# A change to a kernel

A Trainium2 kernel in Tile for eight cores. Each change is traced through the code before it is run; then its result is given, and at the end why.

## The inputs

From the reference program:

~~~python
kernel_name = 'mk_audio_tower_d2_tok_audfeat4096_r4_3700bc'
~~~

The reference program's inputs, by name, type and shape, before any split over the cores:

~~~text
x: bfloat16 [16, 64, 2048]
L0_tok_conv_in_w: bfloat16 [128, 64, 7]
L0_tok_dw_w: bfloat16 [128, 1, 5]
L0_tok_dw_b: bfloat16 [128]
L0_tok_pw_w: bfloat16 [128, 128, 1]
L0_tok_gn1_w: bfloat16 [128]
L0_tok_gn1_b: bfloat16 [128]
L0_tok_gn2_w: bfloat16 [128]
L0_tok_gn2_b: bfloat16 [128]
L0_attn_Wq: bfloat16 [4096, 1024]
L0_attn_Wk: bfloat16 [1024, 1024]
L0_attn_Wv: bfloat16 [1024, 1024]
L0_attn_Wo: bfloat16 [1024, 4096]
L0_ffn_route_w: bfloat16 [8, 1024]
L0_ffn_A: bfloat16 [8, 16, 1024]
L0_ffn_Bw: bfloat16 [8, 1024, 16]
L1_ffn_W: bfloat16 [1024, 1024]
L1_ffn_b: bfloat16 [1024]
L1_ffn_Wq: bfloat16 [256, 1024]
L1_ffn_Wk: bfloat16 [256, 1024]
L1_ffn_A: bfloat16 [8, 16, 1024]
L1_ffn_Bm: bfloat16 [8, 1024, 16]
~~~

## The kernel

This version passes the check below.

~~~python
import ml_dtypes
import numpy as np
import concourse.bass as bass
import concourse.tile as tile
from concourse import mybir
F32 = mybir.dt.float32
BF = mybir.dt.bfloat16
I32 = mybir.dt.int32
U32 = mybir.dt.uint32
ALU = mybir.AluOpType
ACT = mybir.ActivationFunctionType
AX = mybir.AxisListType
GROUPS = [list(range(8))]
ALL = ("core_a", "core_b", "hbm")
EPS = 1e-5
RSQRT_MAGIC = 520030195.48
RSQRT_C0 = (0.5 * 0.5 ** (1.0 / 3.0)) ** (1.0 / 3.0)
D = 1024
def input_shard_spec():
    return {
        "x": (ALL, None, None),
        "L0_attn_Wq": (ALL, None),
        "L0_attn_Wk": (ALL, None),
        "L0_attn_Wv": (ALL, None),
        "L0_attn_Wo": (None, ALL),
        "L0_ffn_A": (ALL, None, None),
        "L0_ffn_Bw": (None, ALL, None),
        "L1_ffn_W": (ALL, None),
        "L1_ffn_Wq": (ALL, None),
        "L1_ffn_Wk": (ALL, None),
        "L1_ffn_A": (ALL, None, None),
        "L1_ffn_Bm": (None, ALL, None),
    }
def _consts():
    bf = ml_dtypes.bfloat16
    t = np.arange(128, dtype=np.float64)
    inv = 1.0 / 500000.0 ** (np.arange(0, 128, 2, dtype=np.float64) / 128)
    ang = np.concatenate([inv, inv])[:, None] * t[None, :]
    rot = np.zeros((128, 128))
    for d in range(64):
        rot[d, d + 64] = -1.0
        rot[d + 64, d] = 1.0
    sq = np.concatenate([np.eye(128), rot.T, -rot.T, np.cos(ang), np.sin(ang)], axis=1)
    n = np.arange(D)
    f = np.arange(512)
    th = 2 * np.pi * ((n[:, None] * f[None, :]) % D) / D
    fc, fs = np.cos(th), np.sin(th)
    fs[:, 0] = (-1.0) ** n
    fwd = np.concatenate([fc, fs], axis=1).reshape(8, 128, D).transpose(1, 0, 2).reshape(128, 8 * D)
    inv_c = fc.T * (2.0 / D)
    inv_c[0] /= 2.0
    inv_c = inv_c.reshape(4, 128, D).transpose(1, 0, 2).reshape(128, 4 * D)
    nyq = (((-1.0) ** n) - 1.0)[None, :] / D
    return sq.astype(bf), fwd.astype(bf), inv_c.astype(bf), nyq.astype(bf)
def kernel(tc, ins, outs):
    nc = tc.nc
    out = outs[0]
    sq_np, fwd_np, inv_np, nyq_np = _consts()
    sq_d = nc.inline_tensor(sq_np, name="c_sq")
    fwd_d = nc.inline_tensor(fwd_np, name="c_fwd")
    inv_d = nc.inline_tensor(inv_np, name="c_inv")
    nyq_d = nc.inline_tensor(nyq_np, name="c_nyq")
    zd = [nc.dram_tensor(f"zd{b}", [128 * 2048, 1], BF) for b in range(2)]
    with (
        tc.sbuf_pool(name="const", bufs=1) as cp,
        tc.sbuf_pool(name="big", bufs=1) as big,
        tc.sbuf_pool(name="src", bufs=1) as sp,
        tc.sbuf_pool(name="keep", bufs=1) as kp,
        tc.sbuf_pool(name="small", bufs=4) as sm,
        tc.psum_pool(name="ps", bufs=6) as pm,
        tc.psum_pool(name="pt", bufs=2) as pt,
    ):
        def psum():
            return pm.tile([128, 512], F32, name="m", tag="m")
        def psum_t():
            return pt.tile([128, 1024], BF, name="t", tag="t")
        def rsqrt(v, neg_var=False):
            ve = sm.tile([128, 1], F32, name="ve")
            z = sm.tile([128, 1], F32, name="z")
            t = sm.tile([128, 1], F32, name="tt")
            if neg_var:
                nc.vector.tensor_scalar(ve[:], v, 0.0, EPS, ALU.min, ALU.subtract)
            else:
                nc.vector.tensor_scalar(ve[:], v, -1.0, EPS, ALU.mult, ALU.subtract)
            nc.vector.tensor_scalar(z[:].bitcast(I32), ve[:].bitcast(I32), -0.5, RSQRT_MAGIC, ALU.mult, ALU.add)
            c = RSQRT_C0
            for _ in range(2):
                nc.vector.scalar_tensor_tensor(t[:], z[:], ve[:], z[:], ALU.mult, ALU.mult)
                nc.vector.scalar_tensor_tensor(z[:], t[:], 3.0 * c * c, z[:], ALU.add, ALU.mult)
                c = 2.0 * c ** 3
            return z
        def stats(chunks):
            st = sm.tile([128, 4, 6], F32, name="st")
            for i, c in enumerate(chunks):
                nc.vector.bn_stats(st[:, i, :], c)
            mv = sm.tile([128, 2], F32, name="mv")
            nc.vector.bn_aggr(mv[:], st[:, : len(chunks), :].rearrange("p a b -> p (a b)"))
            return mv
        def layernorm(h, xn):
            mv = stats([h[:, 0:512], h[:, 512:1024]])
            r = rsqrt(mv[:, 1:2])
            nc.vector.tensor_scalar(xn, h, mv[:, 0:1], r[:], ALU.subtract, ALU.mult)
        def transpose8(xn, dst3):
            p = psum_t()
            for k in range(8):
                nc.tensor.transpose(p[:, k * 128:(k + 1) * 128], xn[:, k * 128:(k + 1) * 128], ident)
            nc.scalar.copy(dst3, p[:].rearrange("p (k t) -> p k t", k=8))
        x2t = kp.tile([128, 2, 2056], BF, name="x2t", tag="x2")
        nc.vector.memset(x2t[:, :, 0:4], 0.0)
        nc.vector.memset(x2t[:, :, 2048:2056], 0.0)
        warm = cp.tile([1, 2], F32, name="warm")
        nc.vector.memset(warm[:], 0.0)
        csq = cp.tile([128, 640], BF, name="csq")
        nc.sync.dma_start(csq[:], sq_d[:, :])
        wc = kp.tile([128, 64, 7], BF, name="wc", tag="qb", bufs=2)
        nc.scalar.dma_start(wc[:], ins["L0_tok_conv_in_w"][:, :, :])
        kvraw = kp.tile([128, 2, 1024], BF, name="kvraw", tag="v")
        nc.sync.dma_start(x2t[0:64, 0, 3:2051], ins["x"][0, :, :])
        nc.scalar.dma_start(x2t[64:128, 0, 2:2050], ins["x"][0, :, :])
        nc.sync.dma_start(kvraw[:, 0, :], ins["L0_attn_Wk"][:, :])
        nc.scalar.dma_start(kvraw[:, 1, :], ins["L0_attn_Wv"][:, :])
        nc.sync.dma_start(x2t[0:64, 1, 3:2051], ins["x"][1, :, :])
        nc.scalar.dma_start(x2t[64:128, 1, 2:2050], ins["x"][1, :, :])
        ident = csq[:, 0:128]
        rotT = csq[:, 128:256]
        nrotT = csq[:, 256:384]
        cosT = csq[:, 384:512]
        sinT = csq[:, 512:640]
        prm = cp.tile([128, 10], BF, name="prm")
        nc.gpsimd.dma_start(prm[:, 0:5], ins["L0_tok_dw_w"][:, 0, :])
        for i, nm in enumerate(["dw_b", "gn1_w", "gn1_b", "gn2_w", "gn2_b"]):
            nc.gpsimd.dma_start(prm[:, 5 + i:6 + i], ins[f"L0_tok_{nm}"][:].rearrange("(p o) -> p o", o=1))
        pw = kp.tile([128, 128], BF, name="pw")
        nc.scalar.dma_start(pw[:], ins["L0_tok_pw_w"][:, :, 0])
        oT0 = sp.tile([128, 8192 // 2], BF, name="oT0", tag="oT0")
        qraw = oT0[:].rearrange("p (a f) -> p a f", a=4)
        for i in range(2):
            nc.sync.dma_start(qraw[:, 2 * i:2 * i + 2, :], ins["L0_attn_Wq"][i * 256:(i + 1) * 256, :].rearrange("(a p) f -> p a f", p=128))
        bw_raw = kp.tile([128, 2, 8, 16], BF, name="bw_raw")
        for i, nm in enumerate(["L0_ffn_Bw", "L1_ffn_Bm"]):
            nc.scalar.dma_start(bw_raw[:, i, :, :], ins[nm].rearrange("e o r -> o e r"))
        oraw = []
        for j in range(2):
            t = kp.tile([128, 4, 512], BF, name=f"oraw{j}", tag=f"h{j}")
            nc.sync.dma_start(t[:], ins["L0_attn_Wo"][j * 512:(j + 1) * 512, :].rearrange("(c p) d -> p c d", p=128))
            oraw.append(t)
        wraw = kp.tile([128, 1024], BF, name="wraw", tag="xn", bufs=2)
        nc.sync.dma_start(wraw[:], ins["L1_ffn_W"][:, :])
        fraw = kp.tile([128, 1024], BF, name="fraw", tag="xn", bufs=2)
        nc.sync.dma_start(fraw[0:32, :], ins["L1_ffn_Wq"][:, :])
        nc.sync.dma_start(fraw[32:64, :], ins["L1_ffn_Wk"][:, :])
        nc.sync.dma_start(fraw[64:80, :], ins["L1_ffn_A"][0, :, :])
        nc.sync.dma_start(fraw[80:96, :], ins["L0_ffn_A"][0, :, :])
        rw_raw = kp.tile([64, 128], BF, name="rw_raw")
        nc.scalar.dma_start(rw_raw[:], ins["L0_ffn_route_w"].rearrange("e (k p) -> (e k) p", p=128))
        prf = cp.tile([128, 10], F32, name="prf")
        ones = cp.tile([128, 128], F32, name="ones")
        nc.vector.memset(ones[:], 1.0 / 128.0)
        iota8 = cp.tile([128, 8], F32, name="iota8")
        nc.gpsimd.iota(iota8[:], pattern=[[1, 8]], base=0, channel_multiplier=0, allow_small_or_imprecise_dtypes=True)
        rowoff = cp.tile([128, 1], F32, name="rowoff")
        nc.gpsimd.iota(rowoff[:], pattern=[[0, 1]], base=1, channel_multiplier=2048, allow_small_or_imprecise_dtypes=True)
        nc.vector.tensor_copy(prf[:], prm[:])
        mA = big.tile([128, 6, 8, 128], BF, name="mA", tag="O0")
        mKV = mA[:, 0:2]
        mQ = mA[:, 2:6]
        mO = sp.tile([128, 4, 1024], BF, name="mO", tag="mO")
        mL = sp.tile([128, 2048], BF, name="mL", tag="mL")
        def wtrans(dst, raw, evac):
            p = psum_t()
            for k in range(8):
                nc.tensor.transpose(p[:, k * 128:(k + 1) * 128], raw(k), ident)
            evac(dst, p[:].rearrange("p (k o) -> p k o", k=8))
        def sends(items):
            with tc.collective(replica_groups=GROUPS, shared_outs=[d for d, _ in items], sems=len(items)) as cc:
                incs = [
                    cc.remote_dma_broadcast_einops(d, s, remote_sem=sem, repeat="R p f -> S p R f")
                    for (d, s), sem in zip(items, cc.sems)
                ]
                for (d, _), sem, inc in zip(items, cc.sems, incs):
                    cc.wait_inc(sem, inc, acquire=[d])
        eKV = big.tile([128, 8, 2048], BF, name="eKV", tag="KV")
        eQ = [big.tile([128, 8, 2048], BF, name=f"eQ{i}", tag=f"Q{i}") for i in range(2)]
        eO = [None, None]
        def group_affine(mv, gamma):
            s2 = sm.tile([128, 2], F32, name="s2")
            nc.vector.tensor_copy(s2[:, 0:1], mv[:, 0:1])
            nc.vector.scalar_tensor_tensor(s2[:, 1:2], mv[:, 0:1], mv[:, 0:1], mv[:, 1:2], ALU.mult, ALU.add)
            p = psum_t()[:].bitcast(F32)
            nc.tensor.matmul(p[:, 0:2], ones[:], s2[:], start=True, stop=True)
            tot = sm.tile([128, 2], F32, name="tot")
            nc.vector.tensor_copy(tot[:], p[:, 0:2])
            var = sm.tile([128, 1], F32, name="var")
            nc.vector.scalar_tensor_tensor(var[:], tot[:, 0:1], tot[:, 0:1], tot[:, 1:2], ALU.mult, ALU.subtract)
            r = rsqrt(var[:], neg_var=True)
            s = sm.tile([128, 1], F32, name="gs")
            nc.vector.tensor_tensor(s[:], r[:], gamma, ALU.mult)
            return s, tot
        h = [None, None]
        xnT = kp.tile([128, 8, 256], BF, name="xnT", tag="xnT")
        def conv1_mm(b, cs):
            out_ = []
            for c in cs:
                p = psum()
                for m in range(4):
                    nc.tensor.matmul(p[:], wcT[:, m, :], x2t[:, b, c * 512 + 2 * m:c * 512 + 2 * m + 512], start=(m == 0), stop=(m == 3))
                out_.append(p)
            return out_
        def conv1_gn(pc):
            mv = stats([p[:] for p in pc])
            s, tot = group_affine(mv, prf[:, 6:7])
            bb = sm.tile([128, 1], F32, name="gb")
            nc.vector.tensor_scalar(bb[:], tot[:, 0:1], -1.0, None, ALU.mult)
            nc.vector.scalar_tensor_tensor(bb[:], bb[:], s[:], prf[:, 7:8], ALU.mult, ALU.add)
            return s, bb
        def conv1_act(b, pc, s, bb):
            g = kp.tile([128, 2, 1028], BF, name=f"g{b}", tag=f"g{b}")
            nc.vector.memset(g[:, :, 0:1], 0.0)
            nc.vector.memset(g[:, :, 1025:1028], 0.0)
            for c in range(4):
                nc.scalar.activation(
                    g[:, :, 256 * c + 1:256 * c + 257], pc[c][:].rearrange("p (t r) -> p r t", r=2),
                    ACT.Gelu, bias=bb[:], scale=s[:])
            return g
        def conv2_mm(g):
            pc = []
            for c in range(2):
                p = psum()
                for k in range(5):
                    o = c * 512 + k // 2
                    nc.tensor.matmul(p[:], w2[:, k, :], g[:, k % 2, o:o + 512], start=(k == 0), stop=(k == 4))
                pc.append(p)
            return pc
        def conv2_gn(b, pc):
            h[b] = kp.tile([128, 1024], F32, name=f"h{b}", tag=f"h{b}")
            mv = stats([p[:] for p in pc])
            nc.vector.tensor_tensor(mv[:, 0:1], mv[:, 0:1], cbias[:], ALU.add)
            s, tot = group_affine(mv, prf[:, 8:9])
            bb = sm.tile([128, 1], F32, name="gb")
            nc.vector.tensor_tensor(bb[:], cbias[:], tot[:, 0:1], ALU.subtract)
            nc.vector.scalar_tensor_tensor(bb[:], bb[:], s[:], prf[:, 9:10], ALU.mult, ALU.add)
            for c in range(2):
                nc.scalar.activation(h[b][:, c * 512:(c + 1) * 512], pc[c][:], ACT.Gelu, bias=bb[:], scale=s[:])
            xn = kp.tile([128, 1024], BF, name="xn", tag="xn", bufs=2)
            layernorm(h[b][:], xn[:])
            return xn
        def qtrans(a):
            wtrans(mQ[:, a], lambda k: qraw[:, a, k * 128:(k + 1) * 128], nc.scalar.copy)
        def otrans(i, evac):
            wtrans(mO[:, i, :].rearrange("p (k o) -> p k o", k=8), lambda k: oraw[k // 4][:, k % 4, i * 128:(i + 1) * 128], evac)
        dve, act = nc.vector.tensor_copy, nc.scalar.copy
        with tc.manual_schedule(engines={mybir.EngineType.PE, mybir.EngineType.Activation}):
            nc.scalar.activation(warm[:, 1:2], warm[:, 0:1], ACT.Gelu)
            wcp = kp.tile([128, 4, 2, 64], BF, name="wcp", tag="pe", bufs=3)
            nc.vector.memset(wcp[:, 3, 1, :], 0.0)
            wcv = wc[:].rearrange("p c k -> p k c")
            nc.vector.tensor_copy(wcp[:, 0:3, :, :], wcv[:, 0:6, :].rearrange("p (m k) c -> p m k c", k=2))
            nc.vector.tensor_copy(wcp[:, 3, 0, :], wcv[:, 6, :])
            wcT = kp.tile([128, 4, 128], BF, name="wcT", tag="pe", bufs=3)
            pwt = psum_t()
            for m in range(4):
                nc.tensor.transpose(pwt[:, m * 128:(m + 1) * 128], wcp[:, m, :, :].rearrange("p k c -> p (k c)"), ident)
            nc.vector.tensor_copy(wcT[:], pwt[:, 0:512].rearrange("p (m o) -> p m o", m=4))
            p0 = conv1_mm(0, (0, 1))
            wtrans(mKV[:, 0], lambda k: kvraw[:, 0, k * 128:(k + 1) * 128], act)
            p0 += conv1_mm(0, (2, 3))
            wtrans(mKV[:, 1], lambda k: kvraw[:, 1, k * 128:(k + 1) * 128], act)
            s0 = conv1_gn(p0)
            p1 = conv1_mm(1, (0, 1))
            pwt = psum_t()
            nc.tensor.transpose(pwt[:, 0:128], pw[:], ident)
            pwT = kp.tile([128, 128], BF, name="pwT")
            nc.scalar.copy(pwT[:], pwt[:, 0:128])
            w2 = kp.tile([128, 5, 128], BF, name="w2")
            for k in range(5):
                nc.scalar.mul(w2[:, k, :], pwT[:], prf[:, k:k + 1])
            pcb = psum_t()[:].bitcast(F32)
            nc.tensor.matmul(pcb[:, 0:1], pwT[:], prm[:, 5:6], start=True, stop=True)
            cbias = cp.tile([128, 1], F32, name="cbias")
            nc.scalar.copy(cbias[:], pcb[:, 0:1])
            g0 = conv1_act(0, p0, *s0)
            for a in range(4):
                qtrans(a)
            p1 += conv1_mm(1, (2, 3))
            q0 = conv2_mm(g0)
            otrans(0, dve)
            otrans(1, act)
            s1 = conv1_gn(p1)
            otrans(2, dve)
            otrans(3, act)
            wtrans(mL[:, 0:1024].rearrange("p (k o) -> p k o", k=8), lambda k: wraw[:, k * 128:(k + 1) * 128], dve)
            g1 = conv1_act(1, p1, *s1)
            pwt = psum_t()
            for k in range(8):
                nc.tensor.transpose(pwt[:, k * 96:(k + 1) * 96], fraw[0:96, k * 128:(k + 1) * 128], ident[0:96, 0:96])
            dve(mL[:, 1024:1792], pwt[:, 0:768])
            xn0 = conv2_gn(0, q0)
            q1 = conv2_mm(g1)
            pwt = psum_t()
            for i in range(2):
                nc.tensor.transpose(pwt[:, i * 128:(i + 1) * 128], bw_raw[:, i, :, :].rearrange("p e r -> p (e r)"), ident)
            nc.tensor.transpose(pwt[:, 256:320], rw_raw[:], ident[0:64, 0:64])
            dve(mL[:, 1792:2048], pwt[:, 0:256])
            rT = cp.tile([128, 8, 8], BF, name="rT")
            dve(rT[:], pwt[:, 256:320].rearrange("p (e k) -> p e k", e=8))
            xn1 = conv2_gn(1, q1)
            nc.scalar.activation(warm[:, 1:2], warm[:, 0:1], ACT.Exp)
            transpose8(xn0[:], xnT[:, :, 0:128])
            transpose8(xn1[:], xnT[:, :, 128:256])
        sends([(eKV[:], mKV.rearrange("p a k d -> p (a k d)"))] + [
            (eQ[i][:], mQ[:, 2 * i:2 * i + 2].rearrange("p a k d -> p (a k d)")) for i in range(2)])
        eO[0] = big.tile([128, 8, 2048], BF, name="eO0", tag="O0")
        sends([(eO[0][:], mO[:, 0:2].rearrange("p a d -> p (a d)"))])
        PE_ORDER = {mybir.EngineType.PE}
        kvv = eKV[:].rearrange("p r (a k d) -> p r a k d", a=2, k=8)
        kr = kp.tile([128, 8, 256], BF, name="kr", tag="g0")
        krr = kp.tile([128, 8, 256], BF, name="krr", tag="g1")
        v = kp.tile([128, 2, 8, 128], BF, name="v", tag="v")
        def rope_parts(p):
            qb = kp.tile([128, 512], BF, name="qb", tag="qb", bufs=2)
            nc.scalar.copy(qb[:], p[:])
            qc = kp.tile([128, 512], BF, name="qc", bufs=4)
            qs = kp.tile([128, 512], BF, name="qs", bufs=4)
            q3 = qb[:].rearrange("p (a t) -> p a t", a=4)
            nc.vector.tensor_tensor(qc[:].rearrange("p (a t) -> p a t", a=4), q3, cosT.unsqueeze(1).to_broadcast([128, 4, 128]), ALU.mult)
            nc.vector.tensor_tensor(qs[:].rearrange("p (a t) -> p a t", a=4), q3, sinT.unsqueeze(1).to_broadcast([128, 4, 128]), ALU.mult)
            return qc, qs
        def kproj(gp):
            p = psum()
            for j in range(2):
                for k in range(8):
                    nc.tensor.matmul(p[:, j * 256:(j + 1) * 256], kvv[:, 2 * gp + j, 0, k, :], xnT[:, k, :], start=(k == 0), stop=(k == 7))
            return rope_parts(p)
        def krot(gp, kc, ks):
            pa = psum()
            nc.tensor.matmul(pa[:], ident, kc[:], start=True, stop=False)
            nc.tensor.matmul(pa[:], rotT, ks[:], start=False, stop=True)
            pb = psum()
            nc.tensor.matmul(pb[:], ident, ks[:], start=True, stop=False)
            nc.tensor.matmul(pb[:], nrotT, kc[:], start=False, stop=True)
            sc = 1.0 / float(np.sqrt(128.0))
            nc.scalar.mul(kr[:, 2 * gp:2 * gp + 2, :], pa[:].rearrange("p (j t) -> p j t", j=2), sc)
            nc.scalar.mul(krr[:, 2 * gp:2 * gp + 2, :], pb[:].rearrange("p (j t) -> p j t", j=2), sc)
        def vproj(b, j):
            p = psum()
            for k in range(8):
                nc.tensor.matmul(p[:].rearrange("p (r d) -> p r d", r=4), xnT[:, k, b * 128:(b + 1) * 128], kvv[:, 4 * j:4 * j + 4, 1, k, :], start=(k == 0), stop=(k == 7))
            nc.scalar.copy(v[:, b, 4 * j:4 * j + 4, :], p[:].rearrange("p (r d) -> p r d", r=4))
        oT1 = kp.tile([128, 4, 8, 128], BF, name="oT1", tag="x2")
        oTa = sp.tile([128, 4, 8, 128], BF, name="oTa", tag="oT0")
        oT = [oTa, oT1]
        def qproj(n):
            i, gq = divmod(n, 2)
            qv = eQ[i // 2][:].rearrange("p r (a k d) -> p r a k d", a=2, k=8)
            parts = []
            for gp in range(2):
                p = psum()
                for j in range(2):
                    for k in range(8):
                        nc.tensor.matmul(p[:, j * 256:(j + 1) * 256], qv[:, 4 * gq + 2 * gp + j, i % 2, k, :], xnT[:, k, :], start=(k == 0), stop=(k == 7))
                parts.append(rope_parts(p))
            return parts
        def scores(n, b, parts):
            gq = n % 2
            ps = psum()
            for j in range(4):
                qc, qs = parts[j // 2]
                sl = slice((j % 2) * 256 + b * 128, (j % 2) * 256 + b * 128 + 128)
                o = ps[:, j * 128:(j + 1) * 128]
                nc.tensor.matmul(o, qc[:, sl], kr[:, 4 * gq + j, b * 128:(b + 1) * 128], start=True, stop=False)
                nc.tensor.matmul(o, qs[:, sl], krr[:, 4 * gq + j, b * 128:(b + 1) * 128], start=False, stop=True)
            nm = sm.tile([128, 4], F32, name="nm")
            nc.vector.tensor_reduce(nm[:], ps[:].rearrange("p (j t) -> p j t", j=4), axis=AX.X, op=ALU.max, negate=True)
            pe = kp.tile([128, 4, 128], BF, name="pe", tag="pe", bufs=3)
            su = sm.tile([128, 4], F32, name="su")
            for j in range(4):
                nc.scalar.activation(pe[:, j, :], ps[:, j * 128:(j + 1) * 128], ACT.Exp, bias=nm[:, j:j + 1], accum_out=su[:, j:j + 1])
            nc.vector.reciprocal(su[:], su[:])
            for j in range(4):
                nc.vector.tensor_scalar(pe[:, j, :], pe[:, j, :], su[:, j:j + 1], None, ALU.mult)
            return pe
        def ptrans(pe):
            pp = psum_t()
            for j in range(4):
                nc.tensor.transpose(pp[:, j * 128:(j + 1) * 128], pe[:, j, :], ident)
            peT = kp.tile([128, 4, 128], BF, name="peT", bufs=2)
            nc.vector.tensor_copy(peT[:], pp[:, 0:512].rearrange("p (j t) -> p j t", j=4))
            return peT
        def av(n, b, peT):
            i, gq = divmod(n, 2)
            pv = psum()
            for j in range(4):
                nc.tensor.matmul(pv[:, j * 128:(j + 1) * 128], v[:, b, 4 * gq + j, :], peT[:, j, :], start=True, stop=True)
            nc.scalar.copy(oT[b][:, i, 4 * gq:4 * gq + 4, :], pv[:].rearrange("p (j t) -> p j t", j=4))
        with tc.manual_schedule(engines=PE_ORDER):
            prev = None
            for gp in range(4):
                cur = kproj(gp)
                if prev:
                    krot(gp - 1, *prev)
                prev = cur
            vproj(0, 0)
            krot(3, *prev)
            for b, j in ((0, 1), (1, 0), (1, 1)):
                vproj(b, j)
            parts = qproj(0)
            peT = None
            for n in range(8):
                pes = [scores(n, b, parts) for b in range(2)]
                if n < 7:
                    parts = qproj(n + 1)
                if peT:
                    av(n - 1, 0, peT[0])
                p0 = ptrans(pes[0])
                if peT:
                    av(n - 1, 1, peT[1])
                peT = [p0, ptrans(pes[1])]
            for b in range(2):
                av(7, b, peT[b])
        eO[1] = big.tile([128, 8, 2048], BF, name="eO1", tag="KV")
        sends([(eO[1][:], mO[:, 2:4].rearrange("p a d -> p (a d)"))])
        eL = big.tile([128, 8, 2048], BF, name="eL", tag="Q0")
        sends([(eL[:], mL[:])])
        tbl = big.tile([128, 16, 1024], BF, name="tbl", tag="Q1")
        rowc = kp.tile([128, 2, 1024], BF, name="rowc", tag="xnT")
        brow = rowc[:, 0, :]
        nyq = rowc[0:1, 1, :]
        nc.sync.dma_start(brow, ins["L1_ffn_b"][:].rearrange("(o d) -> o d", o=1).to_broadcast([128, 1024]))
        nc.sync.dma_start(nyq, nyq_d[:, :])
        nc.sync.dma_start(tbl[:, 0:8, :], fwd_d[:, :].rearrange("p (k f) -> p k f", k=8))
        nc.sync.dma_start(tbl[:, 8:12, :], inv_d[:, :].rearrange("p (k f) -> p k f", k=4))
        corr = tbl[:, 12:16, :].rearrange("p (b a) f -> p b (a f)", b=2).bitcast(F32)
        lw = eL[:, :, 0:1024].rearrange("p r (k o) -> p r k o", k=8)
        lx = eL[:, :, 1024:1792].rearrange("p r (k o) -> p r k o", k=8)
        lb0 = eL[:, :, 1792:1920]
        lb1 = eL[:, :, 1920:2048]
        def oproj(b, acc):
            for c in range(2):
                p = psum()
                for i in range(4):
                    ov = eO[i // 2][:].rearrange("p r (a d) -> p r a d", a=2)
                    for g in range(8):
                        nc.tensor.matmul(p[:], oT[b][:, i, g, :], ov[:, g, i % 2, c * 512:(c + 1) * 512], start=(i == 0 and g == 0), stop=(i == 3 and g == 7))
                        if g % 4 == 3 and (i, g) != (3, 7):
                            yield 0.86, 0.0
                add_h(b, c, p, acc)
                yield 0.86, 0.0
        def add_h(b, c, p, acc):
            hs = h[b][:, c * 512:(c + 1) * 512]
            nc.vector.scalar_tensor_tensor(hs, p[:], 1.0, hs, ALU.mult, ALU.add, accum_out=acc[:, c:c + 1])
        def sums():
            return sm.tile([128, 2], F32, name="acc")
        def center(b, acc):
            negm = sm.tile([128, 1], F32, name="negm")
            nc.vector.tensor_scalar(negm[:], acc[:, 0:1], acc[:, 1:2], -1.0 / D, ALU.add, ALU.mult)
            xc = kp.tile([128, 1024], BF, name="xc", tag="xn", bufs=2)
            nc.vector.tensor_scalar(xc[:, 0:512], h[b][:, 0:512], negm[:], None, ALU.add)
            nc.scalar.activation(xc[:, 512:1024], h[b][:, 512:1024], ACT.Identity, bias=negm[:])
            xt = kp.tile([128, 8, 128], BF, name=f"xt{b}", tag=f"g{b}")
            for half in range(2):
                p = psum_t()
                for k in range(4):
                    c = half * 512 + k * 128
                    nc.tensor.transpose(p[:, k * 128:(k + 1) * 128], xc[:, c:c + 128], ident)
                cp_ = nc.scalar.copy if half else nc.vector.tensor_copy
                cp_(xt[:, half * 4:half * 4 + 4, :], p[:, 0:512].rearrange("p (k t) -> p k t", k=4))
            ss = sm.tile([128, 1], F32, name="ss")
            nc.scalar.activation(sqt[:, b, 0, :].bitcast(BF), h[b][:], ACT.Square, bias=negm[:], accum_out=ss[:])
            return xc, xt, ss
        def inv_var(ss, scale=1.0):
            r2 = sm.tile([128, 1], F32, name="r2")
            nc.vector.tensor_scalar(r2[:], ss[:], 1.0 / (D * scale), EPS / scale, ALU.mult, ALU.add)
            nc.vector.reciprocal(r2[:], r2[:])
            return r2
        def inv_std(ss):
            ve = sm.tile([128, 1], F32, name="var")
            nc.vector.tensor_scalar(ve[:], ss[:], -1.0 / D, None, ALU.mult)
            return rsqrt(ve[:], neg_var=True)
        def experts_T(wh):
            hT = kp.tile([128, 128], BF, name="hT", tag="peT", bufs=2)
            p = psum_t()
            nc.tensor.transpose(p[:, 0:128], wh, ident)
            nc.vector.tensor_copy(hT[:], p[:, 0:128])
            return hT
        def late(b, acc):
            _, xt, ss = center(b, acc)
            yield 0.5, 0.8
            p = psum()
            for k in range(8):
                nc.tensor.matmul(p[:, 128:136], xt[:, k, :], rT[:, :, k], start=(k == 0), stop=(k == 7))
            for k in range(8):
                nc.tensor.matmul(p[:, 0:128].rearrange("p (r e) -> p r e", r=8), xt[:, k, :], lx[:, :, k, 80:96], start=(k == 0), stop=(k == 7))
            r2 = inv_var(ss)
            m8 = sm.tile([128, 8], F32, name="m8")
            i8 = sm.tile([128, 8], U32, name="i8")
            nc.vector.max(m8[:], p[:, 128:136])
            nc.vector.max_index(i8[:], m8[:], p[:, 128:136])
            tw = sm.tile([128, 1], F32, name="tw")
            nc.vector.tensor_tensor(tw[:], m8[:, 0:1], r2[:], ALU.mult)
            hot = sm.tile([128, 8], F32, name="hot")
            nc.vector.tensor_tensor(hot[:], iota8[:], i8[:, 0:1].to_broadcast([128, 8]), ALU.is_equal)
            wh = kp.tile([128, 8, 16], BF, name="wh", tag="qc", bufs=4)
            nc.vector.scalar_tensor_tensor(wh[:], p[:, 0:128].rearrange("p (e r) -> p e r", e=8), tw[:], hot[:].unsqueeze(2).to_broadcast([128, 8, 16]), ALU.mult, ALU.mult)
            yield 0.8, 1.4
            hT = experts_T(wh[:].rearrange("p e r -> p (e r)"))
            yield 0.1, 0.5
            acc = sums()
            for c in range(2):
                p = psum()
                nc.tensor.matmul(p[:].rearrange("p (r o) -> p r o", r=4), hT[:], lb0[:, 4 * c:4 * c + 4, :], start=True, stop=True)
                add_h(b, c, p, acc)
            yield 0.5, 2.2
            z, zt, ss = center(b, acc)
            zrows = zd[b][:, :].rearrange("(p n) o -> p (n o)", p=128)
            nc.sync.dma_start(zrows[:, 0:1024], z[:])
            nc.sync.dma_start(zrows[:, 1024:2048], z[:])
            yield 0.5, 0.8
            sq = []
            for half in range(2):
                p = psum()
                for j in range(4):
                    for k in range(8):
                        f0 = half * 512 + j * 128
                        nc.tensor.matmul(p[:, j * 128:(j + 1) * 128], tbl[:, k, f0:f0 + 128], zt[:, k, :], start=(k == 0), stop=(k == 7))
                s = sqt[:, b, half, :]
                nc.scalar.square(s, p[:])
                sq.append(s)
            pw2 = kp.tile([128, 512], BF, name="pw2", tag="qs", bufs=4)
            nc.vector.tensor_tensor(pw2[:], sq[0], sq[1], ALU.add)
            ny = kp.tile([1, 128], BF, name="ny", tag="qc", bufs=4)
            nc.vector.tensor_copy(ny[:], sq[1][0:1, 0:128])
            r2 = inv_var(ss)
            r = inv_std(ss)
            yield 3.7, 1.3
            cr = corr[:, b, :]
            v = sm.tile([128, 9], F32, name="v9")
            m16 = sm.tile([128, 16], F32, name="m16")
            for c in range(2):
                p = psum()
                for j in range(4):
                    nc.tensor.matmul(p[:], pw2[:, j * 128:(j + 1) * 128], tbl[:, 8 + j, c * 512:(c + 1) * 512], start=(j == 0), stop=False)
                nc.tensor.matmul(p[:], ny[:], nyq[:, c * 512:(c + 1) * 512], start=False, stop=True)
                nc.scalar.copy(cr[:, c * 512:(c + 1) * 512], p[:])
                nc.vector.max(m16[:, c * 8:c * 8 + 8], cr[:, max(1, c * 512):(c + 1) * 512])
            nc.vector.max(v[:, 1:9], m16[:])
            i8 = sm.tile([128, 8], U32, name="i8")
            nc.vector.max_index(i8[:], v[:, 1:9], cr[:, 1:1024])
            io = sm.tile([128, 8], U32, name="io")
            nc.vector.tensor_scalar(io[:], i8[:], rowoff[:], None, ALU.add)
            pat = pats[:, b]
            for k in range(5):
                nc.gpsimd.indirect_dma_start(pat[:, k, :], None, zd[b][:, :], bass.IndirectOffsetOnAxis(ap=io[:, k:k + 1], axis=0))
            nc.vector.tensor_copy(v[:, 0:1], cr[:, 0:1])
            nm = sm.tile([128, 1], F32, name="nm1")
            nc.vector.tensor_scalar(nm[:], v[:, 0:1], v[:, 1:2], r2[:], ALU.max, ALU.mult)
            nc.vector.tensor_scalar(nm[:], nm[:], -1.0, None, ALU.mult)
            ew = sm.tile([128, 6], F32, name="ew")
            sw = sm.tile([128, 1], F32, name="sw")
            nc.scalar.activation(ew[:], v[:, 0:6], ACT.Exp, bias=nm[:], scale=r2[:], accum_out=sw[:])
            nc.vector.reciprocal(sw[:], sw[:])
            nc.vector.tensor_tensor(sw[:], sw[:], r[:], ALU.mult)
            nc.vector.tensor_scalar(ew[:], ew[:], sw[:], None, ALU.mult)
            dg = dgt[:, b]
            for k in range(6):
                nc.vector.tensor_scalar(dg[:, k, :], ident, ew[:, k:k + 1], None, ALU.mult)
            yield 2.3, 10.5
            ps = [psum() for _ in range(2)]
            for k in range(6):
                for c in range(2):
                    src = pat[:, k - 1, :] if k else z[:]
                    nc.tensor.matmul(ps[c][:], dg[:, k, :], src[:, c * 512:(c + 1) * 512], start=(k == 0), stop=(k == 5))
            acc = sums()
            for c in range(2):
                add_h(b, c, ps[c], acc)
            yield 2.6, 2.2
            _, xt, ss = center(b, acc)
            nc.gpsimd.tensor_tensor(h[b][:], h[b][:], brow, ALU.add)
            yield 0.5, 0.8
            p = psum()
            for k in range(8):
                nc.tensor.matmul(p[:].rearrange("p (r o) -> p r o", r=8), xt[:, k, :], lx[:, :, k, 0:64], start=(k == 0), stop=(k == 7))
            p3 = p[:].rearrange("p (r a o) -> p r a o", r=8, a=2)
            sc = 1.0 / float(np.sqrt(32.0))
            r2 = inv_var(ss, sc)
            q = kp.tile([128, 8, 32], F32, name="q", tag="qb", bufs=2)
            nc.scalar.mul(q[:], p3[:, :, 0, :], r2[:])
            nc.vector.tensor_tensor(q[:], q[:], p3[:, :, 1, :], ALU.mult)
            s = sm.tile([128, 8], F32, name="s8")
            nc.vector.tensor_reduce(s[:], q[:], axis=AX.X, op=ALU.add)
            nm = sm.tile([128, 1], F32, name="nm1")
            nc.vector.tensor_reduce(nm[:], s[:], axis=AX.X, op=ALU.max, negate=True)
            su = sm.tile([128, 1], F32, name="su1")
            nc.scalar.activation(s[:], s[:], ACT.Exp, bias=nm[:], accum_out=su[:])
            nc.vector.reciprocal(su[:], su[:])
            pa = psum()
            for k in range(8):
                nc.tensor.matmul(pa[:, 0:128].rearrange("p (r o) -> p r o", r=8), xt[:, k, :], lx[:, :, k, 64:80], start=(k == 0), stop=(k == 7))
            wh = kp.tile([128, 8, 16], BF, name="wh", tag="qc", bufs=4)
            nc.vector.scalar_tensor_tensor(wh[:], pa[:, 0:128].rearrange("p (e r) -> p e r", e=8), su[:], s[:].unsqueeze(2).to_broadcast([128, 8, 16]), ALU.mult, ALU.mult)
            r = inv_std(ss)
            pw_ = [psum() for _ in range(2)]
            pv = [t[:].rearrange("p (r o) -> p r o", r=4) for t in pw_]
            def dense(c, ks):
                for k in ks:
                    nc.tensor.matmul(pv[c], xt[:, k, :], lw[:, 4 * c:4 * c + 4, k, :], start=(k == 0), stop=False)
            dense(0, range(8))
            dense(1, range(4))
            hT = experts_T(wh[:].rearrange("p e r -> p (e r)"))
            dense(1, range(4, 8))
            for c in range(2):
                nc.tensor.matmul(pv[c], hT[:], lb1[:, 4 * c:4 * c + 4, :], start=False, stop=True)
                nc.vector.scalar_tensor_tensor(obt[:, b, c, :], pw_[c][:], r[:], h[b][:, c * 512:(c + 1) * 512], ALU.mult, ALU.add)
            yield 6.5, 0.0
        with tc.manual_schedule(engines=PE_ORDER):
            acc = [sums() for _ in range(2)]
            for _ in oproj(0, acc[0]):
                pass
            sqt = sp.tile([128, 2, 2, 512], F32, name="sqt", tag="mO")
            dgt = sp.tile([128, 2, 6, 128], BF, name="dgt", tag="mL")
            obt = kp.tile([128, 2, 2, 512], BF, name="obt", tag="v")
            o1, l0, l1 = oproj(1, acc[1]), late(0, acc[0]), late(1, acc[1])
            now, live, pats, done_o = 0.0, {"l0": 2.2}, None, False
            gens = {"l0": l0, "l1": l1}
            steps = {"l0": 0, "l1": 0}
            while live or not done_o:
                ready = [k for k in ("l1", "l0") if k in live and live[k] <= now and (done_o or steps[k] < 6)]
                if not ready and not done_o:
                    st = next(o1, None)
                    if st is None:
                        done_o = True
                        live["l1"] = now + 2.2
                        pats = big.tile([128, 2, 5, 1024], BF, name="pats", tag="O0")
                        ogt = big.tile([128, 2, 2, 8, 512], BF, name="ogt", tag="KV")
                    else:
                        now += st[0]
                    continue
                k = ready[0] if ready else min(live, key=live.get)
                now = max(now, live[k])
                st = next(gens[k], None)
                if st is None:
                    del live[k]
                else:
                    now += st[0]
                    live[k] = now + st[1]
                    steps[k] += 1
        pieces = [(b, c) for b in range(2) for c in range(2)]
        sends([(ogt[:, b, c], obt[:, b, c, :]) for b, c in pieces])
        ov = out[:, :, :].rearrange("(r two) s d -> two s r d", two=2)
        for b, c in pieces:
            nc.sync.dma_start(ov[b][:, :, c * 512:(c + 1) * 512], ogt[:, b, c])
~~~

## The check

Each version is built for the chip and then run in the instruction-level simulator with its race detector on. The run must end, and the outputs must be finite and agree with the reference within bounds. A version can fail by a data race, a semaphore race, a deadlock, NaN or inf, wrong values, a read of memory that it has not written, or a refusal by the build. The simulator fills memory that was never written with NaN and refuses most reads of bytes that still belong to an earlier tile. Tile gives a tile its slot at its first write; tiles of one tag take their slots in the order in which the code first writes them, while other ready work may be reordered; a deadlock over slots is found when the kernel is built.

## Change 1, to the kernel above

~~~diff
--- before.py
+++ after.py
@@ -1,8 +1,10 @@
+import contextlib
 import ml_dtypes
 import numpy as np
 import concourse.bass as bass
 import concourse.tile as tile
 from concourse import mybir
+from concourse.libnrt import PhysicalAddress, get_dma_mask_from_physical, logical_to_physical_core_id
 F32 = mybir.dt.float32
 BF = mybir.dt.bfloat16
 I32 = mybir.dt.int32
@@ -611,7 +613,26 @@
                 nc.tensor.matmul(pv[c], hT[:], lb1[:, 4 * c:4 * c + 4, :], start=False, stop=True)
                 nc.vector.scalar_tensor_tensor(obt[:, b, c, :], pw_[c][:], r[:], h[b][:, c * 512:(c + 1) * 512], ALU.mult, ALU.add)
             yield 6.5, 0.0
-        with tc.manual_schedule(engines=PE_ORDER):
+        ov = out[:, :, :].rearrange("(r two) s d -> two s r d", two=2)
+        def send_out(cc, b):
+            for arm in tc.SwitchCoreId([mybir.EngineType.Pool, mybir.EngineType.SP], n=128):
+                me = arm.logical % 8
+                ids = [logical_to_physical_core_id(arm.logical - me + r, 0) for r in range(8)]
+                masks = [get_dma_mask_from_physical(i, ids[0]) for i in ids]
+                root = PhysicalAddress.from_phys(ids[0])
+                if not me:
+                    cc.wait_entry_barrier(synchronizes=[ogt[:]])
+                for c in range(2):
+                    cols = slice(c * 512, (c + 1) * 512)
+                    if me:
+                        cc.remote_dma(ogt[:, b, c, me, :], obt[:, b, c, :], remote_sem=cc.sems[2 * b + c], local_sem=None,
+                                      pid=root.pnc, routing_id=root.rid, dma_engine_mask=masks[me])
+                    else:
+                        nc.sync.dma_start(ov[b][:, 0, cols], obt[:, b, c, :])
+                        cc.wait_inc(cc.sems[2 * b + c], sum(bin(m).count("1") for m in masks[1:]), acquire=[ogt[:, b, c]])
+                        nc.sync.dma_start(ov[b][:, 1:8, cols], ogt[:, b, c, 1:8])
+        with contextlib.ExitStack() as stack:
+            stack.enter_context(tc.manual_schedule(engines=PE_ORDER))
             acc = [sums() for _ in range(2)]
             for _ in oproj(0, acc[0]):
                 pass
@@ -631,6 +652,7 @@
                         live["l1"] = now + 2.2
                         pats = big.tile([128, 2, 5, 1024], BF, name="pats", tag="O0")
                         ogt = big.tile([128, 2, 2, 8, 512], BF, name="ogt", tag="KV")
+                        cc = stack.enter_context(tc.collective(replica_groups=GROUPS, shared_outs=[ogt[:]], sems=4))
                     else:
                         now += st[0]
                     continue
@@ -639,12 +661,8 @@
                 st = next(gens[k], None)
                 if st is None:
                     del live[k]
+                    send_out(cc, int(k[1]))
                 else:
                     now += st[0]
                     live[k] = now + st[1]
                     steps[k] += 1
-        pieces = [(b, c) for b in range(2) for c in range(2)]
-        sends([(ogt[:, b, c], obt[:, b, c, :]) for b, c in pieces])
-        ov = out[:, :, :].rearrange("(r two) s d -> two s r d", two=2)
-        for b, c in pieces:
-            nc.sync.dma_start(ov[b][:, :, c * 512:(c + 1) * 512], ogt[:, b, c])
~~~

### Trace

1. The hunks, in order.
- Imports: `contextlib`, plus three names from `concourse.libnrt`.
- `ov` moves up. A new `send_out(cc, b)` switches by core id on Pool and SP. It touches `ogt`, `obt`, `out` and `cc.sems[2*b+c]`.
- The `with` becomes an `ExitStack` holding the PE manual schedule.
- A collective with 4 semaphores and `shared_outs=[ogt[:]]` is entered where `ogt` (tag KV) is made.
- `send_out` runs when a `late` generator ends.
- The final broadcast and four output DMAs are removed.

2. Names. `send_out` reads `ogt`, which is bound in the loop at `st is None`. Can `send_out` run before that? A generator advances while `done_o` is false only with `steps[k] < 6`. `late` yields ten times, so it cannot end by then. The `min(live, ...)` branch is reached only once `done_o` is true. `cc` and `ogt` are therefore bound. `int(k[1])` gives 0 for "l0" and 1 for "l1". `oproj` assigns its own local `ov`, so the kernel-level `ov` does not disturb it.

3. The loop by hand, calling T the moment `done_o` turns true. l1 becomes live at T+2.2, and l0 has done at most 6 steps. Taking l0 at 6, it runs part 7 (2.3) and waits 10.5, until T+12.8. l1 runs parts 1 to 5 to about T+9.6, with its next part live at about T+10.4. Part 6 ends near T+14.1. l0 part 8 ends near 16.7. l1 part 7, with its five indirect DMAs, ends near 19.0. l0 parts 9 and 10 end near 26.8, and l0 then ends, so `send_out(cc, 0)` is traced. l1 parts 8 to 10 follow, then `send_out(cc, 1)`. Between the two switches only l1's `nc.gpsimd.tensor_tensor(h[b][:], h[b][:], brow, ALU.add)` needs Pool.

4. Shapes. `ogt` is [128, 2, 2, 8, 512] in both versions, so the SBUF sum does not change. The remote destination `ogt[:, b, c, me, :]` is [128, 512], and so is the source `obt[:, b, c, :]`. `ov[b]` is [s, r, d]. `ov[b][:, 0, cols]` is [128, 512], and `ov[b][:, 1:8, cols]` is [128, 7, 512], equal to `ogt[:, b, c, 1:8]`. All are SBUF or DRAM operands of DMAs with equal dtype, so no cast is asked of an SP queue.

5. Coverage on the root. Slot 0 of `ogt` is never sent. Is it read? The two output DMAs read `obt` for row 0 and `1:8` of `ogt` for the rest. Slot `me` is written by peer `me`: 1 at the first, 4 in the middle, 7 at the last. With b and c each 0 and 1, all 16 rows and both column halves of `out` are written on the root. No unwritten slot is read. The row order also holds: `(r two)` gives row 2r+b, and r equals `arm.logical % 8`, the group rank under `GROUPS`.

6. Semaphores. Each (b, c) pair has its own index: 0, 1, 2, 3. Seven peers increment one semaphore and the root waits once for the sum of the bit counts of `masks[1:]`. Could a partial count pass the wait? The Trainium skill's DMA page says each participating engine posts one ordered increment after its data, and that only the full count means all has landed. The wait asks for all seven peers' full masks, and no later transfer uses that semaphore. Each peer passes `masks[me]`, from the same function and the same root. A different (b, c) cannot fill the count. The arithmetic closes, on the reading that `remote_dma` increments once per engine of its mask. That helper's body is not printed.

7. Entry barrier. `ogt` takes tag KV, which held `eO[1]`. A peer might send while the root's `oproj(1)` still reads `eO[1]`. What holds it? `wait_entry_barrier` appears only under `if not me`, on the receiver. In `sends`, no explicit barrier is written, and `remote_dma_broadcast_einops` goes straight into a shared output. So sends inside a collective would carry that wait, and the root, which sends nothing, needs the explicit one. This is an inference; the body of `remote_dma` is not printed. The collective is entered after `oproj(1)` has been traced to its end, so its ready signal can be tied to the release of the KV tile through `shared_outs=[ogt[:]]`.

8. The barrier is called twice on the root, for b=0 and b=1. Would the second hang? If the wait is a threshold it passes at once, and a sender likewise makes four sends under one entry. The printed lines give no consuming wait.

9. Cycle question. The root's switch waits for seven peers' b=0 pieces, possibly blocking Pool and SP. Do those pieces need the root? They need each peer's own `obt[:, 0]` and the barrier. The root's readiness needs its `oproj(1)`, which finishes on PE before the switch and needs nothing from Pool's later work. Each peer's b=0 path needs its indirect DMAs, traced before the switch. The root's `tensor_tensor` for l1 is only delayed. For b=1 the peers depend on their own l1 alone. No cycle appears.

10. Source lifetime. With `local_sem=None` the kernel names no local semaphore for a peer's read of `obt`. Is `obt` overwritten? While the b=0 transfer reads `obt[:, 0]`, late(1) writes `obt[:, 1]`, which is disjoint. `obt` holds tag "v" to the end, with no later tile. The writers of `obt[:, b, c]` are VectorE instructions before the switch in trace order, and Tile orders the read after them. This closes.

11. PSUM and PE. No PSUM tile or matmul is changed. The switch names Pool and SP only, so the PE manual order does not include it. `ExitStack` closes the collective before the schedule, in nesting order.

12. Removed work. The old tail let every core write `out`; now only cores with `me == 0` do. Would a non-root `out` be read? The check is described only as comparing outputs, and the lines that collect them are not printed. `input_shard_spec` names inputs only. All eight cores formerly wrote identical full outputs, so one root copy is enough if the output is taken from the root or from shared memory. Otherwise unwritten bytes would appear as NaN. This stays open.

13. Switch arms. `n=128` yields ids 0 to 127. `arm.logical - me + r` ranges from 0 to 127, so each group of eight gets its own root. Python-side state across arms belongs to the unseen builder, and no printed line shows a conflict.

14. Weighing. Shapes, slots, semaphore indices and lifetimes close, and no wait cycle is visible. The remaining risks are the peers' unwritten `out` (NaN) and the builder's treatment of the barrier inside arms. The riskiest new access is the peers' write into the root's `ogt` slot over old `eO[1]`. It is closed by `shared_outs=[ogt[:]]` with the entry barrier, on the inference of step 7. A pass is the likelier result.

Verdict before the run: it passes the check (chance of passing: 70 in 100).

### Result

The version passed the check.

## Why change 1 passed

A near version read memory that it had not written, or went out of bounds:

~~~text
concourse.bass_interp.WorkerFailure: Worker process crashed during simulation: 3 (exit code 1), 7 (exit code 1)
Worker 3 raised RuntimeError: Attempt to read data for sbuf tensor ogt_2028 (id: 256) accessed memory that's potentially conflicting with
- eO1_1699 (line 422, id: 223)
(The other workers' errors are in this exception's `raised`, and on stderr.)
~~~

From that version to this one:

~~~diff
--- before.py
+++ after.py
@@ -616,5 +616,5 @@
         ov = out[:, :, :].rearrange("(r two) s d -> two s r d", two=2)
         def send_out(cc, b):
-            for arm in tc.SwitchCoreId([mybir.EngineType.Pool], n=128):
+            for arm in tc.SwitchCoreId([mybir.EngineType.Pool, mybir.EngineType.SP], n=128):
                 me = arm.logical % 8
                 ids = [logical_to_physical_core_id(arm.logical - me + r, 0) for r in range(8)]
@@ -624,12 +624,12 @@
                     cc.wait_entry_barrier(synchronizes=[ogt[:]])
                 for c in range(2):
+                    cols = slice(c * 512, (c + 1) * 512)
                     if me:
                         cc.remote_dma(ogt[:, b, c, me, :], obt[:, b, c, :], remote_sem=cc.sems[2 * b + c], local_sem=None,
                                       pid=root.pnc, routing_id=root.rid, dma_engine_mask=masks[me])
                     else:
+                        nc.sync.dma_start(ov[b][:, 0, cols], obt[:, b, c, :])
                         cc.wait_inc(cc.sems[2 * b + c], sum(bin(m).count("1") for m in masks[1:]), acquire=[ogt[:, b, c]])
-            for c in range(2):
-                nc.sync.dma_start(ov[b][:, 0, c * 512:(c + 1) * 512], obt[:, b, c, :])
-                nc.sync.dma_start(ov[b][:, 1:8, c * 512:(c + 1) * 512], ogt[:, b, c, 1:8])
+                        nc.sync.dma_start(ov[b][:, 1:8, cols], ogt[:, b, c, 1:8])
         with contextlib.ExitStack() as stack:
             stack.enter_context(tc.manual_schedule(engines=PE_ORDER))
~~~

The place most easily broken is the non-root core's view of `ogt`. Only the root receives into it. Cores with `me` from 1 to 7 enter an arm that writes a peer's memory and put nothing into their own `ogt`, whose slot (tag KV) held `eO[1]` before.

In the passing version `nc.sync.dma_start(ov[b][:, 1:8, cols], ogt[:, b, c, 1:8])` stands in the `else` arm. Only the core that announces `cc.wait_inc(cc.sems[2 * b + c], ..., acquire=[ogt[:, b, c]])` executes the read, so it waits for that arm's count and finds the slots 1 to 7 that its peers filled. Slot 0 is never read: row 0 comes from `obt`. `mybir.EngineType.SP` is in the switch list because the reads are issued from `nc.sync` inside an arm.

The near version had both output DMAs after the switch, so all eight cores read `ogt[:, b, c, 1:8]`. The message names workers 3 and 7, whose `me` is 2 and 6, not the root. On worker 3 the bytes still belonged to `eO1`, as it says: `ogt_2028` conflicts with `eO1_1699`. Worker 7's own error is not printed; it runs the same code. The rule, from the message and the check's text, is that most reads of bytes still belonging to an earlier tile are refused, as this DMA read was.

On a chip. No chip run of this version is shown, and a pass in the simulator leaves that open.

The trace in hindsight. The forecast was right. Step 5 covers the deciding reads on the root, where slots 1 to 7 are filled, though it never states that no other core reads `ogt`.

Step 9 is false in its mechanism: "The root's switch waits for seven peers' b=0 pieces, possibly blocking Pool and SP." By default `cc.wait_inc` executes nothing and holds no engine; in the b=0 switch it is the root's later reads of `ogt[:, b, c]` that wait, and those are issued from SP, so the count does not delay l1's `nc.gpsimd.tensor_tensor`. Its no-cycle finding stands.

Steps 7, 8 and 13 rested on unprinted bodies (`remote_dma`, the barrier, the arms), and step 6 on one increment per mask engine; the run reported no fault there. Step 12's doubt is settled for this check: `out` written by the root alone was accepted.

To carry over. When a broadcast is replaced by a gather to one core, check that every read of the gathered buffer stands in the arm of the core that receives it, or reads bytes that the reading core has itself written to that buffer, since elsewhere nothing is received into it; here it still held the earlier tile.
